# A change to a kernel

A Trainium2 kernel in raw Bass. Each change is traced through the code before it is run; then its result is given, and at the end why.

## The inputs

From the reference program:

~~~python
kernel_name = 'mk_conv_attn_hybrid_d2_conv_nchw384_r4_64b4a9'
~~~

The reference program's inputs, by name, type and shape:

~~~text
x: float32 [32, 96, 28, 28]
L0_conv_gate_w: float32 [96, 4]
L0_conv_gate_b: float32 [4]
L0_conv_w1: float32 [4, 96, 96]
L0_conv_b1: float32 [4, 96]
L0_conv_w2: float32 [4, 96, 96]
L0_conv_b2: float32 [4, 96]
L1_attn_qkv_w: float32 [96, 288]
L1_attn_qkv_b: float32 [288]
L1_attn_proj_w: float32 [96, 96]
L1_attn_proj_b: float32 [96]
L1_attn_lambda_k1: float32 [12, 8]
L1_attn_lambda_v1: float32 [12, 8]
L1_attn_lambda_k2: float32 [12, 8]
L1_attn_lambda_v2: float32 [12, 8]
L1_ffn_W1: float32 [384, 96]
L1_ffn_b1: float32 [384]
L1_ffn_W2: float32 [96, 384]
L1_ffn_b2: float32 [96]
~~~

## The kernel

This version passes the check below. Parts that the changes do not touch are left out, as marked.

~~~python
from contextlib import ExitStack
import numpy as np
import concourse.bass as bass
from concourse import mybir
ALU = mybir.AluOpType
ACT = mybir.ActivationFunctionType
AX = mybir.AxisListType
F32 = mybir.dt.float32
F16 = mybir.dt.float16
BF16 = mybir.dt.bfloat16
I32 = mybir.dt.int32
P = 128
BATCH, C, HW = 32, 96, 784
HALF = HW // 2
TOK = 112
CHUNKS = HW // TOK
CH_A = 4
E = 4
HID = E * C
TILES = HID // P
HEADS, HD = 12, 8
GN_GROUPS = 32
# ... lines 23 to 34 stand in the diff
W1_GS = HID // QGROUPS
W2_GS = C // QGROUPS
# ... lines 37 to 39 left out
GN_EPS = 1e-5
# ... lines 41 to 43 left out
F32_EXPONENT = 0x7F800000
W1_TINY = 1e-30
# ... lines 46 to 52 stand in the diff
    row = np.arange(C)
    same_head = row[:, None] // HD == row[None, :] // HD
# ... lines 55 to 62 left out
    for n in range(PARTS):
        for e in range(E):
            k[n * E + e, K_EXPERT + TILES * E + e] = 1.0
# ... lines 66 to 78 stand in the diff
            k[row, K_SEL + 2 + e] = 1.0
    return k
def wait_count(eng, sem, count):
    if isinstance(count, int) and count <= 0:
        return
    eng.wait_ge(sem, count)
def wait_apart(eng, sem, count, passed):
    eng.wait_ge(sem, count)
    eng.sem_inc(passed, 1)
def build(nc, x, gate_w, gate_b, w1, b1, w2, b2, qkv_w, qkv_b, proj_w, proj_b,
          lk1, lv1, lk2, lv2, W1, fb1, W2, fb2, consts, out):
    with ExitStack() as ctx:
        def sb(name, shape, dt=F32):
            return ctx.enter_context(nc.sbuf_tensor(name, shape, dt))
        def sem(name):
            return ctx.enter_context(nc.semaphore(name))
        ctx.enter_context(nc.allow_non_contiguous_dma(reason="small parameter columns"))
        ctx.enter_context(nc.allow_low_precision(reason="float32 carried as exact parts"))
        S = [ctx.enter_context(nc.psum_tensor(f"slot{k}", [P, 2, 512], F32)) for k in range(4)]
# ... lines 98 to 105 left out
        con = sb("con", [P, K_END])
# ... lines 107 to 120 left out
        differ = sb("differ", [1, 1], mybir.dt.int32)
        ones_b = sb("ones_b", [P, TOK], BF16)
        ones_f = sb("ones_f", [P, P])
        gw = sb("gw", [C, E])
# ... lines 125 to 146 left out
        pow_half = sb("pow_half", [P, CHUNKS])
        big = sb("big", [C + PARTS, BATCH, 2, HW], F16)
        x_all = big[0:C, :, :, :].rearrange("p b s n -> p (b s n)").bitcast(F32).rearrange(
            "p (b n) -> p b n", n=HW)
        y2_all = x_all
        stage = sb("stage", [P, 8 * HW])
        gn_scale = sb("gn_scale", [C, BATCH])
        gn_shift = sb("gn_shift", [C, BATCH])
        w0 = sb("w0", [TOK, BATCH * CHUNKS])
        ymax = sb("ymax", [P, QIMAGES * TILES])
        y2max = sb("y2max", [C, QIMAGES])
# ... lines 158 to 175 stand in the diff
        flags = sb("flags", [P, 2, E])
        flag_tmp = sb("flag_tmp", [P, 2, TILES + 1, E])
        row_flag = sb("row_flag", [P, 2, TILES + 1])
        differ_f = sb("differ_f", [1, 1])
# ... lines 180 to 223 left out
        gate_params = sem("gate_params")
        x_loaded = [sem(f"x_loaded{r}") for r in range(2)]
        ones_ready = sem("ones_ready")
        bigones_ready = sem("bigones_ready")
        setup_T = sem("setup_T")
        setup_dve = sem("setup_dve")
# ... lines 230 to 235 stand in the diff
        wmean_sum = sem("wmean_sum")
        wmean_ready = sem("wmean_ready")
        signs_ready = sem("signs_ready")
        parts_split = sem("parts_split")
# ... lines 240 to 246 stand in the diff
        gn_group = sem("gn_group")
        gn_sq_ready = sem("gn_sq_ready")
        gn_between = sem("gn_between")
        gn_var_ready = sem("gn_var_ready")
        gn_rstd = sem("gn_rstd")
        gn_coef = sem("gn_coef")
        gates_done = sem("gates_done")
        lbias_sum = sem("lbias_sum")
        lbias_ready = sem("lbias_ready")
        lrow_ready = sem("lrow_ready")
        diff_ready = sem("diff_ready")
        geq_ready = sem("geq_ready")
        rank_ready = sem("rank_ready")
        seen_ready = sem("seen_ready")
# ... lines 261 to 270 left out
        xn_lo_ready = sem("xn_lo_ready")
        w1_scaled = sem("w1_scaled")
        z_ready = sem("z_ready")
        h_ready = sem("h_ready")
# ... lines 275 to 334 left out
        x_bcn = x.rearrange("b c h w -> b c (h w)")
        out_bcn = out.rearrange("b c h w -> b c (h w)")
        FIRST, LAST = 4, BATCH
# ... lines 338 to 353 stand in the diff
                i = 2 * m + r
                if load:
                    wait_count(sp, yx_ready, i + 1)
                    sp.dma_start(xs[r][:, :], x_bcn[i + 2]).then_inc(xs_loaded[r], 16)
                if not isinstance(i, int) or i >= 2:
                    sp.wait_ge(t2T_evac, i - 1)
                    sp.dma_start(out_bcn[i - 2], t2T[r][:, :]).then_inc(t2T_stored[r], 16)
# ... lines 361 to 394 left out
            for j in range(QB):
                sp.wait_ge(tail_ready, j + 1)
                sp.dma_start(out_bcn[QIMAGES - QB + j], t2_tail[:, j, :]).then_inc(tail_stored[j % 2], 16)
            for r in range(2):
                sp.wait_ge(tail_stored[r], 16 * (QB // 2))
                sp.wait_ge(o_stored[r], 16 * FINISHED)
        @block.gpsimd
        def _(pool):
            nc.gpsimd.memset(ones_b[:, :], 1.0).then_inc(ones_ready, 1)
            nc.gpsimd.memset(ones_f[:, :], 1.0).then_inc(ones_ready, 1)
            nc.gpsimd.memset(minus_one[:, :], -1.0).then_inc(ones_ready, 1)
# ... lines 406 to 420 stand in the diff
                ins.then_inc(pool_step, 1)
                pool.wait_ge(pool_step, steps[0])
            def bf16_parts(dst, src, rows, width, masks):
# ... lines 424 to 428 left out
                then(nc.gpsimd.tensor_scalar(c, h, masks[:, 1:2], None, ALU.mult))
                then(nc.gpsimd.tensor_tensor(b, b, c, ALU.subtract))
# ... lines 431 to 437 stand in the diff
            gn_power(4)
            rows = slice(0, B_ROWS)
            bf16_parts(b2_parts[:, :], b2r[:, :], rows, C, con[rows, K_PART:K_PART + 2])
            for u in range(5, UNITS):
                gn_power(u)
            def rstd(n, b):
                pool.wait_ge(ln_mean[n], b + 1)
                nc.gpsimd.tensor_tensor(ln_ve[n][:, :], ln_mv[n][:, :, 1], ln_eps[:, :],
                                        ALU.add).then_inc(ln_var[n], 1)
                pool.wait_ge(ln_var[n], b + 1)
                nc.gpsimd.tensor_tensor(ln_rs[n][:, :], ln_ve[n][:, :], pow_half[0:TOK, 0:CHUNKS],
                                        ALU.pow).then_inc(ln_rstd[n], 1)
            def xn_rest(r, i):
                pool.wait_ge(xn_hi_ready, i + 1)
                nc.gpsimd.tensor_tensor(xn_lo[r][:, :], xn[r][:, :], xn_hi[r][:, :],
                                        ALU.subtract).then_inc(xn_lo_ready, 1)
            def step(m, r, next_=True):
                i = 2 * m + r
                if next_:
                    xn_rest(1 - r, i + 1)
                rstd(0, i)
                if not isinstance(i, int) or 0 < i <= QIMAGES:
                    rstd(1, i - 1)
# ... lines 461 to 469 left out
        def _(act):
# ... lines 471 to 491 left out
            act.wait_ge(*CONSTS_SET)
            act.dma_start(projb[0:1, :], proj_b.rearrange("(a n) -> a n", a=1)).then_inc(projb_loaded, 16)
            def squares(u):
# ... lines 495 to 541 stand in the diff
                    wait_count(act, z_ready, 3 * (i - 1))
                    wait_count(act, xn_lo_ready, i - 1)
                else:
                    wait_apart(act, z_ready, 3 * (i - 1), act_passed)
                    wait_apart(act, xn_lo_ready, i - 1, act_passed)
                nc.scalar.activation(xn[r][:, :], xs[r][:, :], ACT.Identity, scale=gn_scale[:, bass.ds(i, 1)],
                                     bias=gn_shift[:, bass.ds(i, 1)]).then_inc(xn_ready, 1)
                wait_apart(act, xn_ready, i + 1, act_passed)
                nc.scalar.copy(xn_hi[r][:, :], xn[r][:, :]).then_inc(xn_hi_ready, 1)
# ... lines 551 to 553 left out
            def step(m, r, experts=True, attend=True, out_=True, ffn=True, next_=True, between=False):
                i = 2 * m + r
                one, other = one_other(r)
                def relu(t):
                    act.wait_ge(z_ready, 3 * i + t + 1)
                    nc.scalar.activation(hT[:, t, :].rearrange("p (a n) -> p a n", a=2),
                                         halves((0, one, 2)[t], P),
                                         ACT.Relu, scale=w1_unit[:, t:t + 1],
                                         bias=b1c[:, t:t + 1]).then_inc(h_ready, 1)
                def exp_kv(q, k, j0, n):
                    act.wait_ge(kv_ready, 2 * (i - 1) + q + 1)
                    nc.scalar.activation(ekv[:, j0:j0 + n, :], chunks(k, n, 256, 2 * C), ACT.Exp,
                                         bias=minus_one[:, :]).then_inc(e_ready, 1)
                if experts:
                    relu(0)
                    relu(1)
                    relu(2)
                if attend:
                    act.wait_ge(x1T_ready, i)
                    nc.scalar.copy(*channels(xh1T[0:C, :], 0)).then_inc(xh1T_ready, 1)
                if out_:
                    act.wait_ge(t2p_ready, i - 1)
                    wait_count(act, t2T_stored[r], 16 * (m - 1))
                    nc.scalar.copy(*channels(t2T[r][:, :], one)).then_inc(t2T_evac, 1)
                if attend:
                    exp_kv(0, other, 0, CH_A)
                    exp_kv(1, 0, CH_A, CHUNKS - CH_A)
                if out_ and ffn:
                    wait_apart(act, x2p_ready, i - 1, act_passed)
                    nc.scalar.copy(*channels(big[0:C, i - 2, 0, :], other)).then_inc(hi_ready, 1)
                if experts and next_:
                    norm_image(m + r, 1 - r, i + 1)
                if between:
                    gate_exps(0)
                    act.wait_ge(signs_ready, 1)
                    nc.scalar.copy(W2last[:, :], W2b[:, TILES - 1, :])
                    gate_exps(1)
                if attend:
                    act.wait_ge(stp_ready, i)
                    nc.scalar.copy(St[:, :], S[one][0:C, 1, 0:C + 1]).then_inc(st_ready, 1)
# ... lines 594 to 600 stand in the diff
                for r in range(2):
                    step(m, r)
            step(LAST // 2 - 1, 0)
            step(LAST // 2 - 1, 1, next_=False)
            step(LAST // 2, 0, experts=False, ffn=False)
            def gelu_tile(g, b, t):
                wait_count(act, parts_ready, 3 * b + t - 2)
                wait_apart(act, y1_ready, 3 * b + t + 1, act_passed)
                nc.scalar.activation(gel[:, t, :].rearrange("p (a n) -> p a n", a=2), halves(t, P),
                                     ACT.Gelu, scale=s1[:, bass.ds(g, 1)]).then_inc(gelu_ready, 1)
            def gelu_hi(b, t, r):
                wait_apart(act, gelu_ready, 3 * b + t + 1, act_passed)
                if t == 0:
                    wait_count(act, y2_ready, b - 1)
                    if not isinstance(b, int):
                        act.sem_inc(act_passed, 1)
# ... lines 617 to 644 left out
        def _(pe):
            mm = nc.tensor.matmul
            def tr(o, i, start=True):
                rows = i.shape[0]
                return mm(o, i, ident[0:rows, 0:rows], start=start, stop=True, is_transpose=True,
                          skip_group_check=True)
            def group_stats(u):
                pe.wait_ge(gn_mv_ready, u + 1)
                mm(S[0][0:C, u % 2, 16:16 + UNIT], con[0:C, K_OWN:K_OWN + C], gn_mv[:, u % 2, :, 0],
                   start=True, stop=True, skip_group_check=True)
                mm(S[0][0:C, u % 2, 0:2 * UNIT], con[0:C, K_GROUP:K_GROUP + C],
                   gn_mv[:, u % 2, :, :].rearrange("p j k -> p (j k)"),
                   start=True, stop=False, skip_group_check=True).then_inc(gn_group, 1)
            def group_between(u):
# ... lines 659 to 719 stand in the diff
                tr(S[2][:, 1, t * C:(t + 1) * C],
                   w2_raw[:, :, :].rearrange("p e d -> p (e d)")[:, t * P:(t + 1) * P])
            tr(S[2][0:C, 1, HID:HID + C + 1], qkvw[:, 0:C])
            for t in range(TILES):
                tr(S[3][0:C, 0, t * P:(t + 1) * P], W1_raw[:, t, :])
            for t in range(TILES):
                tr(S[3][:, 1, t * C:(t + 1) * C], W2_raw[:, t * P:(t + 1) * P])
# ... lines 727 to 760 stand in the diff
                    for h in range(2):
                        ins = mm(S[k][:, h, 0:HALF], w[:, rows], x_part[:, h * HALF:(h + 1) * HALF],
                                 start=n == 0, stop=n == 2, skip_group_check=True)
                ins.then_inc(z_ready, 1)
            def to_channels(k, src, done):
                for j in range(CHUNKS):
                    ins = tr(flat(k)[0:C, j * P:j * P + TOK], src[:, j, :], start=j % CH_A == 0)
                ins.then_inc(done, 1)
# ... lines 769 to 790 left out
            def presences():
                pe.wait_ge(present_ready, 1)
                mm(S[3][:, 1, 0:2 * E], ones_f[0:ROWS, :], seen_e[:, :, :].rearrange("p k e -> p (k e)"),
                   start=True, stop=True, skip_group_check=True).then_inc(counts_ready, 1)
                pe.wait_ge(fold_in, 1)
                pe.wait_ge(parts_split, 2)
# ... lines 797 to 803 stand in the diff
            def y1_max_spread():
                pe.wait_ge(gdiag_ready, 1)
                mm(S[2][:, 1, 0:QGROUPS], ones_f[0:QGROUPS, :], gdiag[:, :], start=True, stop=True).then_inc(gbc, 1)
            def step(m, r, experts=True, attend=True, out_=True, ffn=True, scales=False):
                nonlocal mixed
                i = 2 * m + r
                one, other = one_other(r)
                def kv(q, k, j0, n):
                    for j in range(n):
# ... lines 813 to 819 stand in the diff
                    hidden(0, 0, r)
                    wait_count(pe, ymax_done, 3 * (i - 3) + 2)
                    if isinstance(i, int) and i == 1:
# ... lines 823 to 830 stand in the diff
                    pe.wait_ge(xh1_ready, i)
                    if not experts:
                        pe.wait_ge(ymax_done, 3 * QIMAGES)
                    to_channels(0, xh1, x1T_ready)
                if experts:
                    pe.wait_ge(h_ready, 3 * i + 2)
                if out_:
                    pe.wait_ge(t2_ready, i - 1)
                    to_channels(one, t2, t2p_ready)
# ... lines 840 to 846 stand in the diff
                    wait_count(pe, t2_ready, i - 1)
# ... lines 848 to 860 left out
                if experts:
                    mix(1, 2, r, True, CH_A + 1, CHUNKS - CH_A - 1).then_inc(yx_ready, 1)
                    if attend:
# ... lines 864 to 869 stand in the diff
                        pe.wait_ge(t1_ready, i + 1)
                if attend:
# ... lines 872 to 906 left out
            mixed = None
# ... lines 908 to 941 left out
            def group_scale_2(g):
                pe.wait_ge(g2one_ready, g + 1)
                mm(S[3][0:C, 1, 400:401], ones_f[0:1, 0:C], g2one[:, :], start=True, stop=True,
                   skip_group_check=True).then_inc(g2bc, 1)
# ... lines 946 to 967 left out
        def _(dve):
            V = nc.vector
            links = [0]
            def link(ins):
# ... lines 972 to 1033 stand in the diff
                ins.then_inc(w0_step, 1)
                dve.wait_ge(w0_step, w_links[0])
# ... lines 1036 to 1041 left out
            def first_weights(g):
# ... lines 1043 to 1050 left out
                wlink(V.tensor_tensor(gm[:, 2, :], gm[:, 2, :], gm[:, 3, :], ALU.max))
                wlink(V.tensor_tensor(gm[:, 2, :], gm[:, 2, :], gm[:, 4, :], ALU.subtract))
# ... lines 1053 to 1064 stand in the diff
            link(V.tensor_scalar(w1_unit[:, :].bitcast(I32), w1_max[:, :].bitcast(I32), F32_EXPONENT, None,
                                 ALU.bitwise_and))
            link(V.reciprocal(w1_inv[:, :], w1_unit[:, :]))
            V.tensor_tensor(w1_raw[:, :, :], w1_raw[:, :, :],
                            w1_inv[:, :].rearrange("p (t a) -> p t a", a=1).to_broadcast([P, TILES, C]),
                            ALU.mult).then_inc(w1_scaled, 1)
            V.tensor_tensor(lam_e[:, 2:4], lam[:, 0:4:2], lam[:, 1:4:2], ALU.mult).then_inc(lam_prod, 1)
# ... lines 1072 to 1077 left out
            V.tensor_copy(w2T[:, :, :], S[2][:, 1, 0:TILES * C].rearrange("p (t c) -> p t c", c=C)).then_inc(setup_copied, 1)
            V.tensor_reduce(wsum[0:C, 0, :], S[3][0:C, 0, 0:QGROUPS * W1_GS].rearrange("p (g n) -> p g n", n=W1_GS),
                            AX.X, ALU.add)
            V.tensor_reduce(wsum[:, 1, :], S[3][:, 1, 0:TILES * C].rearrange("p (t c) -> p t c", c=C)[
# ... lines 1082 to 1110 stand in the diff
            dve.wait_ge(counts_ready, 1)
            link(V.tensor_scalar(flags[:, :, :].rearrange("p k e -> p (k e)"), S[3][:, 1, 0:2 * E], 1.0, None, ALU.min))
            link(V.tensor_tensor(flags[:, 0, :], flags[:, 0, :], flags[:, 1, :], ALU.subtract))
            expert = con[:, K_EXPERT:K_EXPERT + (TILES + 1) * E].rearrange("p (t e) -> p t e", e=E)
            for v in range(2):
                fl = flags[:, v, :].rearrange("p (a e) -> p a e", a=1).to_broadcast([P, TILES + 1, E])
                ins = V.tensor_tensor(flag_tmp[:, v, :, :], expert, fl, ALU.mult)
# ... lines 1118 to 1124 stand in the diff
                                None, ALU.mult)
                return V.tensor_tensor(w2s[:, v, :, :], w2T[:, :, :],
# ... lines 1127 to 1132 left out
            dve.wait_ge(w0_ready, 1)
            first_weights_in(1)
            dve.wait_ge(conv_ready, 1)
            mixed = dve.value_load(differ[0:1, 0:1], min_val=0, max_val=1)
            def mask_a(i, k):
                dve.wait_ge(a_ready, i)
                V.tensor_tensor(Am[:, :], S[k][0:C, 0, 0:C], gauss[:, :], ALU.mult).then_inc(am_ready, 1)
# ... lines 1140 to 1172 left out
            def step(m, r, experts=True, attend=True, out_=True, ffn=True, scales=False):
                i = 2 * m + r
                a, f = i - 1, i - 2
                one, other = one_other(r)
# ... lines 1177 to 1337 left out
~~~

## The check

Each version is built for the chip and then run in the instruction-level simulator with its race detector on. The run must end, and the outputs must be finite and agree with the reference within bounds. A version can fail by a data race, a semaphore race, a deadlock, NaN or inf, wrong values, a read of memory that it has not written, or a refusal by the build. The simulator fills memory that was never written with NaN and refuses most reads of bytes that still belong to an earlier tile. The race detector takes semaphore waits and drains, with what follows from them, as order. Queue order serves between TensorE's matmuls and transposes, except in the row-tile case below; on another engine it does not order a compute instruction's write after an earlier compute instruction's read, whatever the distance. It also counts as data races, when nothing orders them, two engines on one PSUM bank and 32-partition quadrant, reads included; two matmuls from different row tiles of one tiling mode into one bank and quadrant; and two Pool instructions in which different Q7 cores both read or both write the same 16 partitions, the cores being counted from each operand's start partition. A wait on an engine's compute instruction covers its earlier compute instructions. Most reads of SBUF or PSUM bytes last written under another tensor's name are refused, padding included.

## Change 1, to the kernel above

~~~diff
--- before.py
+++ after.py
@@ -23,12 +23,16 @@
 GN_C = C // GN_GROUPS
 UNIT = 4
 UNITS = BATCH // UNIT
-GATE = 16
+GATE = 8
 GATES = BATCH // GATE
-ROWS = GATE * E
+G_COLS = GATE * E
+PIECES = [0, 2 * TOK, 4 * TOK, 5 * TOK]
+PIECE = 2 * TOK
+ROWS = len(PIECES) * G_COLS
 PAIRS = [(a, b) for a in range(E) for b in range(a + 1, E)]
-PAIR_ROWS = GATE * len(PAIRS)
-ZW = 2 * ROWS - E
+SIDE = ROWS // 2
+PAIR_ROWS = SIDE // E * len(PAIRS)
+ZW = 2 * G_COLS - E
 QGROUPS = 5
 QB = BATCH // QGROUPS
 QIMAGES = QGROUPS * QB
@@ -46,7 +50,7 @@
 PARTS = 3
 B_ROWS = PARTS * E
 (K_ID, K_GAUSS, K_HEAD, K_GROUP, K_OWN, K_EXPERT, K_PART, K_PART96, K_LAST, K_DIFF, K_RANK, K_SEL, K_END) = np.cumsum(
-    [0, P, C, C, C, C, (TILES + 1) * E, 2, 2, C + 1, PAIR_ROWS, ROWS, 2 + E]).tolist()
+    [0, P, C, C, C, C, (TILES + 1) * E, 2, 2, C + 1, PAIR_ROWS, SIDE, 2 + E]).tolist()
 def shape_constants():
     k = np.zeros((P, K_END), np.float32)
     k[:, K_ID:K_ID + P] = np.eye(P)
@@ -66,13 +70,15 @@
             k[n * E + e, K_PART:K_PART + 2] = n >= 1, n >= 2
         k[C + n, K_PART96:K_PART96 + 2] = n >= 1, n >= 2
     k[0, K_LAST + C] = 1.0
-    for j in range(GATE):
+    for j in range(SIDE // E):
         for n, (a, b) in enumerate(PAIRS):
             pair = j * len(PAIRS) + n
-            k[j * E + a, K_DIFF + pair] = 1.0
-            k[j * E + b, K_DIFF + pair] = -1.0
+            for side in (0, SIDE):
+                k[side + j * E + a, K_DIFF + pair] = 1.0
+                k[side + j * E + b, K_DIFF + pair] = -1.0
             k[pair, K_RANK + j * E + a] = -1.0
             k[pair, K_RANK + j * E + b] = 1.0
+    for j in range(ROWS // E):
         for e in range(E):
             row = j * E + e
             k[row, K_SEL:K_SEL + 2] = e - (E - 1), e - (E - 1) + 1
@@ -158,18 +164,20 @@
         gn_st = sb("gn_st", [C, 2, UNIT, 2, 6])
         gn_mv = sb("gn_mv", [C, 2, UNIT, 2])
         gn_sq = sb("gn_sq", [C, 2, UNIT])
-        gn_var = sb("gn_var", [C, 2, UNIT])
+        gn_nmean = sb("gn_nmean", [C, UNITS, UNIT])
+        gn_var = sb("gn_var", [C, UNITS, UNIT])
+        gn_eps = sb("gn_eps", [C, 1])
         zg = stage[0:C, 1960:1960 + 2 * UNIT * ZW].rearrange("p (a j w) -> p a j w", a=2, w=ZW)
-        sg = sb("sg", [C + 1, GATES, ROWS])
+        sg = sb("sg", [C + 1, GATES, G_COLS])
         lbias = sb("lbias", [ROWS, GATES])
-        lrow = [stage[0:ROWS, g * HW:(g + 1) * HW] for g in range(GATES)]
-        geq = stage[0:PAIR_ROWS, GATES * HW:GATES * HW + HALF].bitcast(BF16)
-        rank_w = sb("rank_w", [PAIR_ROWS, ROWS], BF16)
-        hit = stage[0:ROWS, 4928:4928 + 2 * HALF].bitcast(BF16).rearrange("p (k n) -> p k n", k=4)
-        seen = sb("seen", [ROWS, 2, GATES, 2])
+        lrow = [stage[0:ROWS, g * PIECE:(g + 1) * PIECE] for g in range(GATES)]
+        geq = stage[0:PAIR_ROWS, GATES * PIECE:(GATES + 1) * PIECE].bitcast(BF16).rearrange("p (q n) -> p q n", q=2)
+        rank_w = sb("rank_w", [PAIR_ROWS, SIDE], BF16)
+        hit = stage[0:ROWS, 4928:4928 + PIECE].bitcast(BF16).rearrange("p (k n) -> p k n", k=2)
+        seen = sb("seen", [ROWS, 2, GATES])
         seen_any = sb("seen_any", [ROWS, 2])
         seen_e = sb("seen_e", [ROWS, 2, E])
-        NG = CHUNKS * GATE
+        NG = CHUNKS * 2 * GATE
         ge = stage[0:TOK, 3360:3360 + NG * E].rearrange("p (n e) -> p n e", e=E)
         gm = stage[0:TOK, 3808:3808 + 6 * NG].rearrange("p (k n) -> p k n", k=6)
         gpair = stage[0:TOK, 4480:4480 + 4 * NG].rearrange("p (k n a) -> p k n a", k=2, a=2)
@@ -230,6 +238,7 @@
         w0_step = sem("w0_step")
         pool_step = sem("pool_step")
         fold_in = sem("fold_in")
+        flags_ready = sem("flags_ready")
         wsum_ready = sem("wsum_ready")
         lam_prod = sem("lam_prod")
         lam_exp = sem("lam_exp")
@@ -240,7 +249,11 @@
         projb_loaded = sem("projb_loaded")
         wq_ready = sem("wq_ready")
         bn_ready = sem("bn_ready")
+        x_tail = sem("x_tail")
         unit_gated = sem("unit_gated")
+        gn_nmean_ready = sem("gn_nmean_ready")
+        gn_shifted = sem("gn_shifted")
+        gn_shares = sem("gn_shares")
         setup_copied = sem("setup_copied")
         w0_ready = sem("w0_ready")
         gn_mv_ready = sem("gn_mv_ready")
@@ -338,16 +351,19 @@
         N_GATE_PARAMS = 3
         TWO_ONES = float(np.frombuffer(np.array([1.0, 1.0], np.float16).tobytes(), np.float32)[0])
         N_PARAMS = 17
-        CONSTS_SET = (ones_ready, 8)
+        CONSTS_SET = (ones_ready, 9)
         @block.sync
         def _(sp):
             for r in range(2):
                 sp.dma_start(x_all[:, 4 * r:4 * r + 4, :],
                              x_bcn[4 * r:4 * r + 4].rearrange("b c n -> c b n")).then_inc(x_loaded[r], 16)
-            for u in range(2, UNITS):
+            for u in range(2, UNITS - 1):
                 sp.wait_ge(x_loaded[u % 2], 16 * (u // 2))
                 sp.dma_start(x_all[:, u * UNIT:(u + 1) * UNIT, :],
                              x_bcn[u * UNIT:(u + 1) * UNIT].rearrange("b c n -> c b n")).then_inc(x_loaded[u % 2], 16)
+            for b, before, done in ((BATCH - 4, x_loaded[1], x_loaded[1]), (BATCH - 2, x_loaded[0], x_tail)):
+                sp.wait_ge(before, 16 * (UNITS // 2 - (before is x_loaded[1])))
+                sp.dma_start(x_all[:, b:b + 2, :], x_bcn[b:b + 2].rearrange("b c n -> c b n")).then_inc(done, 16)
             for r in range(2):
                 sp.dma_start(xs[r][:, :], x_bcn[r]).then_inc(xs_loaded[r], 16)
             def step(m, r, load=True):
@@ -406,15 +422,33 @@
             nc.gpsimd.memset(ln_eps[:, :], LN_EPS).then_inc(ones_ready, 1)
             nc.gpsimd.memset(pow_half[:, :], -0.5).then_inc(ones_ready, 1)
             nc.gpsimd.memset(projb[:, :], 0.0).then_inc(ones_ready, 1)
+            nc.gpsimd.memset(gn_eps[:, :], GN_EPS).then_inc(ones_ready, 1)
             pool.wait_ge(ones_ready, CONSTS_SET[1] - 2)
             nc.gpsimd.memset(xh1T[C:C + 1, :], 1.0).then_inc(ones_ready, 1)
             nc.gpsimd.memset(zg[:, :, :, :].rearrange("p a j w -> p (a j w)"), 0.0).then_inc(ones_ready, 1)
+            pool.wait_ge(gate_params, 16 * N_GATE_PARAMS)
             pool.wait_ge(*CONSTS_SET)
             nc.gpsimd.memset(big[C:C + PARTS, 0:QIMAGES, 0, :].bitcast(F32), TWO_ONES).then_inc(bigones_ready, 1)
             def gn_power(u):
+                b0 = u * UNIT
+                scale, shift = gn_scale[:, b0:b0 + UNIT], gn_shift[:, b0:b0 + UNIT]
+                gwv = gw[:, :].rearrange("p (a e) -> p a e", a=1).to_broadcast([C, UNIT, E])
+                def each(v):
+                    return v.rearrange("p (n a) -> p n a", a=1).to_broadcast([C, UNIT, E])
                 pool.wait_ge(gn_var_ready, u + 1)
-                nc.gpsimd.tensor_tensor(gn_scale[:, u * UNIT:(u + 1) * UNIT], gn_var[:, u % 2, :],
-                                        pow_half[0:C, 0:UNIT], ALU.pow).then_inc(gn_rstd, 1)
+                nc.gpsimd.tensor_tensor(scale, gn_var[:, u, :], pow_half[0:C, 0:UNIT],
+                                        ALU.pow).then_inc(gn_rstd, 1)
+                pool.wait_ge(gn_rstd, u + 1)
+                if u >= 2:
+                    pool.wait_ge(unit_gated, u - 1)
+                nc.gpsimd.tensor_tensor(zg[:, u % 2, :, G_COLS - E:G_COLS], gwv, each(scale),
+                                        ALU.mult).then_inc(gn_coef, 1)
+                pool.wait_ge(gn_nmean_ready, u + 1)
+                nc.gpsimd.tensor_tensor(shift, gn_nmean[:, u, :], scale, ALU.mult).then_inc(gn_shifted, 1)
+                pool.wait_ge(gn_shifted, u + 1)
+                g, j0 = b0 // GATE, b0 % GATE * E
+                nc.gpsimd.tensor_tensor(sg[0:C, g, j0:j0 + UNIT * E].rearrange("p (j e) -> p j e", e=E), gwv,
+                                        each(shift), ALU.mult).then_inc(gn_shares, 1)
             steps = [0]
             def then(ins):
                 steps[0] += 1
@@ -431,7 +465,6 @@
                 nc.gpsimd.tensor_copy(dst, b).then_inc(parts_split, 1)
             for u in range(4):
                 gn_power(u)
-            pool.wait_ge(gate_params, 16 * N_GATE_PARAMS)
             pool.wait_ge(params_loaded, 16 * N_PARAMS)
             rows = slice(C, C + PARTS)
             bf16_parts(W1b[rows, :], fb1r[rows, :], rows, HID, con[rows, K_PART96:K_PART96 + 2])
@@ -495,47 +528,47 @@
                 act.wait_ge(gn_group, u + 1)
                 nc.scalar.activation(gn_sq[:, u % 2, :], S[0][0:C, u % 2, 16:16 + UNIT],
                                      ACT.Square).then_inc(gn_sq_ready, 1)
-            def logit_rows(g, h):
-                act.wait_ge(gates_done, 2 * g + h + 1)
-                if h == 0:
-                    act.wait_ge(lbias_ready, g + 1)
-                nc.scalar.activation(lrow[g][:, h * HALF:(h + 1) * HALF], S[1][0:ROWS, h, 0:HALF], ACT.Identity,
+                act.wait_ge(gn_between, u + 1)
+                nc.scalar.activation(gn_var[:, u, :], S[0][0:C, u % 2, 1:2 * UNIT:2], ACT.Identity,
+                                     bias=gn_eps[:, :]).then_inc(gn_var_ready, 1)
+                nc.scalar.activation(gn_nmean[:, u, :], S[0][0:C, u % 2, 0:2 * UNIT:2], ACT.Copy,
+                                     scale=-1.0).then_inc(gn_nmean_ready, 1)
+            def logit_rows(g):
+                act.wait_ge(lbias_sum, g + 1)
+                nc.scalar.copy(lbias[:, g:g + 1], S[0][0:ROWS, 1, 24:25]).then_inc(lbias_ready, 1)
+                act.wait_ge(gates_done, g + 1)
+                act.wait_ge(lbias_ready, g + 1)
+                nc.scalar.activation(lrow[g][:, :], S[1][0:ROWS, g % 2, 0:PIECE], ACT.Identity,
                                      bias=lbias[:, g:g + 1]).then_inc(lrow_ready, 1)
-            def logit_bias(g):
-                act.wait_ge(lbias_sum, g + 1)
-                nc.scalar.copy(lbias[:, g:g + 1], S[0][0:ROWS, 0, 24:25]).then_inc(lbias_ready, 1)
             def gate_exps(g):
                 for n in range(2):
                     act.wait_ge(gate_exp_in, 2 * g + n + 1)
                     o = (ge[:, :, :], gm[:, 5, :])[n]
                     nc.scalar.activation(o, o, ACT.Exp).then_inc(gate_exp, 1)
-            for u in range(4):
-                squares(u)
+            squares(0)
+            squares(1)
+            logit_rows(0)
+            squares(2)
+            squares(3)
+            logit_rows(1)
+            squares(4)
             act.wait_ge(setup_T, 1)
             nc.scalar.activation(wqT[:, :], S[2][0:C, 1, HID:HID + C + 1], ACT.Copy,
                                  scale=float(HD) ** -0.5).then_inc(wq_ready, 1)
             nc.scalar.activation(lam_e[:, 0:2], S[2][0:C, 0, 400:402], ACT.Exp).then_inc(lam_exp, 1)
-            act.wait_ge(gn_group, 5)
-            logit_bias(0)
-            squares(4)
-            logit_rows(0, 0)
-            logit_rows(0, 1)
             squares(5)
+            logit_rows(2)
             act.wait_ge(wmean_ready, 1)
             for g in range(QGROUPS):
                 cols = slice(g * W1_GS, (g + 1) * W1_GS)
                 nc.scalar.activation(W1b[0:C, cols], S[3][0:C, 0, cols], ACT.Sign, bias=wmean[0:C, 0, g:g + 1])
+            squares(6)
             for g in range(QGROUPS):
                 cols = slice(g * W2_GS, (g + 1) * W2_GS)
                 ins = nc.scalar.activation(
                     W2b[:, :, cols], S[3][:, 1, 0:TILES * C].rearrange("p (t c) -> p t c", c=C)[:, :, cols],
                     ACT.Sign, bias=wmean[:, 1, g:g + 1])
             ins.then_inc(signs_ready, 1)
-            squares(6)
-            squares(7)
-            logit_bias(1)
-            logit_rows(1, 0)
-            logit_rows(1, 1)
             def norm_image(m, r, i):
                 act.wait_ge(xs_loaded[r], 16 * (m + 1))
                 if isinstance(i, int):
@@ -594,7 +627,10 @@
                     act.wait_ge(rp_ready, i)
                     nc.scalar.copy(R[:, :], S[one][0:C + 1, 0, 0:C]).then_inc(r_ready, 1)
             norm_image(0, 0, 0)
-            step(0, 0, attend=False, out_=False, between=True)
+            norm_image(0, 1, 1)
+            squares(7)
+            logit_rows(3)
+            step(0, 0, attend=False, out_=False, between=True, next_=False)
             for i in range(1, FIRST):
                 step(i // 2, i % 2, out_=i >= 2)
             with act.Fori(FIRST // 2, LAST // 2 - 1) as m:
@@ -659,61 +695,67 @@
                 pe.wait_ge(gn_sq_ready, u + 1)
                 mm(S[0][0:C, u % 2, 1:2 * UNIT:2], con[0:C, K_GROUP:K_GROUP + C], gn_sq[:, u % 2, :],
                    start=False, stop=True, skip_group_check=True).then_inc(gn_between, 1)
-            def gate_image(b, h):
-                j = b % GATE
-                o = ROWS - E - E * j
-                return mm(S[1][0:ROWS, h, 0:HALF], zg[:, b // UNIT % 2, b % UNIT, o:o + ROWS],
-                          x_all[:, b, h * HALF:(h + 1) * HALF], start=j == 0, stop=j == GATE - 1,
-                          skip_group_check=True)
-            def logit_shift(g):
-                mm(S[0][0:ROWS, 0, 24:25], sg[:, g, :], ones_f[0:C + 1, 0:1],
-                   start=True, stop=True, skip_group_check=True).then_inc(lbias_sum, 1)
-            def pair_differences(g, h):
-                pe.wait_ge(lrow_ready, 2 * g + h + 1)
-                mm(S[2][0:PAIR_ROWS, h, 0:HALF], con[0:ROWS, K_DIFF:K_DIFF + PAIR_ROWS],
-                   lrow[g][:, h * HALF:(h + 1) * HALF], start=True, stop=True,
-                   skip_group_check=True).then_inc(diff_ready, 1)
-            def ranks(g, h):
-                pe.wait_ge(geq_ready, 2 * g + h + 1)
-                mm(S[2][0:ROWS, h, 0:HALF], rank_w[:, :], geq[:, h * HALF:(h + 1) * HALF],
-                   start=True, stop=True, skip_group_check=True).then_inc(rank_ready, 1)
+            def gate_unit(u):
+                g = u // 2
+                pe.wait_ge(gn_coef, u + 1)
+                if u % 2 == 0 and g >= 2:
+                    pe.wait_ge(lrow_ready, g - 1)
+                for j in range(UNIT):
+                    k = u % 2 * UNIT + j
+                    o = G_COLS - E - E * k
+                    for p, first in enumerate(PIECES):
+                        ins = mm(S[1][p * G_COLS:(p + 1) * G_COLS, g % 2, 0:PIECE],
+                                 zg[:, u % 2, j, o:o + G_COLS], x_all[:, u * UNIT + j, first:first + PIECE],
+                                 start=k == 0, stop=k == GATE - 1, skip_group_check=True)
+                ins.then_inc(unit_gated, 1)
+                if u % 2 == 1:
+                    pe.wait_ge(gn_shares, u + 1)
+                    for p in range(len(PIECES)):
+                        ins = mm(S[0][p * G_COLS:(p + 1) * G_COLS, 1, 24:25], sg[:, g, :], ones_f[0:C + 1, 0:1],
+                                 start=True, stop=True, skip_group_check=True)
+                    ins.then_inc(lbias_sum, 1)
+                    pe.wait_ge(unit_gated, u + 1)
+                    pe.sem_inc(gates_done, 1)
+            def pair_differences(g):
+                pe.wait_ge(lrow_ready, g + 1)
+                wait_count(pe, geq_ready, g)
+                for q in range(2):
+                    rows = slice(q * SIDE, (q + 1) * SIDE)
+                    ins = mm(S[2][0:PAIR_ROWS, 0, q * PIECE:(q + 1) * PIECE], con[rows, K_DIFF:K_DIFF + PAIR_ROWS],
+                             lrow[g][rows, :], start=True, stop=True, skip_group_check=True)
+                ins.then_inc(diff_ready, 1)
+            def ranks(g):
+                pe.wait_ge(geq_ready, g + 1)
+                wait_count(pe, seen_ready, g)
+                for q in range(2):
+                    ins = mm(S[2][q * SIDE:(q + 1) * SIDE, 1, 0:PIECE], rank_w[:, :], geq[:, q, :],
+                             start=True, stop=True, skip_group_check=True)
+                ins.then_inc(rank_ready, 1)
             def logit_tokens(g):
-                for c in range(CHUNKS):
-                    ins = tr(S[3][0:TOK, g, g * 16 + c * ROWS:g * 16 + (c + 1) * ROWS],
-                             lrow[g][:, c * TOK:(c + 1) * TOK], start=c == 0)
+                pe.wait_ge(lrow_ready, 2 * g + 2)
+                for b in range(2):
+                    for c, o, rows in ((0, 0, 3 * G_COLS), (1, 3 * G_COLS, ROWS)):
+                        o += 16 * g + b * 7 * G_COLS
+                        ins = tr(S[3][0:TOK, g, o:o + rows], lrow[2 * g + b][0:rows, c * TOK:(c + 1) * TOK],
+                                 start=b == 0 and c == 0)
                 ins.then_inc(ltok_ready, 1)
-            def gate_unit(u, last_of_batch=False):
-                pe.wait_ge(gn_coef, u + 1)
-                if u == UNITS // GATES:
-                    pe.wait_ge(lrow_ready, 2)
-                if not last_of_batch:
-                    for j in range(UNIT):
-                        for h in range(2):
-                            ins = gate_image(u * UNIT + j, h)
-                        if j == 0:
-                            group_stats(u + 1)
-                        if j == 1:
-                            group_between(u + 1)
-                    ins.then_inc(unit_gated, 1)
-                    return
-                for h in range(2):
-                    ins = gate_image(u * UNIT, h)
-                if u + 1 < UNITS:
-                    group_stats(u + 1)
-                for h in range(2):
-                    for j in range(1, UNIT):
-                        ins = gate_image(u * UNIT + j, h)
-                    ins.then_inc(gates_done, 1)
-                    if h == 0 and u + 1 < UNITS:
-                        group_between(u + 1)
+            def unit(u, differ_of=None):
+                group_stats(u)
+                if differ_of is not None:
+                    pair_differences(differ_of)
+                group_between(u)
+                if differ_of is not None:
+                    ranks(differ_of)
+                gate_unit(u)
             pe.wait_ge(gate_params, 16 * N_GATE_PARAMS)
             pe.wait_ge(*CONSTS_SET)
-            group_stats(0)
-            group_between(0)
-            for u in range(3):
-                gate_unit(u)
+            unit(0)
+            unit(1)
+            unit(2, 0)
+            unit(3)
             pe.wait_ge(params_loaded, 16 * N_PARAMS)
             pe.wait_ge(w1_scaled, 1)
+            pe.wait_ge(seen_ready, 1)
             for t in range(TILES):
                 tr(S[2][0:C, 0, t * P:(t + 1) * P], w1_raw[:, t, :])
             for t in range(TILES):
@@ -727,34 +769,16 @@
             pe.wait_ge(lam_prod, 1)
             mm(S[2][0:C, 0, 400:402], con[0:C, K_HEAD:K_HEAD + C], lam_e[:, 2:4],
                start=True, stop=True, skip_group_check=True).then_inc(setup_T, 1)
-            pe.wait_ge(gn_coef, 4)
-            logit_shift(0)
-            gate_unit(3, last_of_batch=True)
+            unit(4)
             pe.wait_ge(wsum_ready, 1)
             mm(S[3][0:C, 0, 400:400 + QGROUPS], ones_f[0:C, 0:C], wsum[0:C, 0, :], start=True, stop=True,
                skip_group_check=True)
             mm(S[3][:, 1, 400:400 + QGROUPS], ones_f[:, :], wsum[:, 1, :], start=True, stop=True,
                skip_group_check=True).then_inc(wmean_sum, 1)
-            gate_unit(4)
             pe.wait_ge(setup_copied, 1)
-            for h in range(2):
-                pair_differences(0, h)
-            for h in range(2):
-                ranks(0, h)
-            gate_unit(5)
-            pe.wait_ge(signs_ready, 1)
-            logit_tokens(0)
-            gate_unit(6)
-            pe.wait_ge(gn_coef, 8)
-            pe.wait_ge(lbias_ready, 1)
-            logit_shift(1)
-            gate_unit(7, last_of_batch=True)
-            pe.wait_ge(seen_ready, 2)
-            for h in range(2):
-                pair_differences(1, h)
-            logit_tokens(1)
-            for h in range(2):
-                ranks(1, h)
+            unit(5, 1)
+            unit(6, 2)
+            unit(7)
             def hidden(t, k, r):
                 rows = slice(t * P, (t + 1) * P)
                 for n, (w, x_part) in enumerate(((w1_hi, xn_hi[r]), (w1_hi, xn_lo[r]), (w1_lo, xn_hi[r]))):
@@ -797,7 +821,6 @@
                 pe.wait_ge(projb_loaded, 16)
                 pe.wait_ge(conv_ready, 1)
                 pe.wait_ge(bigones_ready, 1)
-                return pe.value_load(differ[0:1, 0:1], min_val=0, max_val=1)
             def y1_max_row():
                 pe.wait_ge(gmax_ready, 1)
                 tr(S[2][0:QGROUPS, 0, 0:P], gmax1[:, :]).then_inc(gmaxT, 1)
@@ -813,7 +836,20 @@
                         ins = mm(chunks(k, n, 256, 2 * C)[:, j, :], xh1T[:, (j0 + j) * TOK:(j0 + j + 1) * TOK],
                                  qkvw[:, C:3 * C], start=True, stop=True, skip_group_check=True)
                     ins.then_inc(kv_ready, 1)
-                if experts:
+                if isinstance(i, int) and i == 0:
+                    pe.wait_ge(xn_lo_ready, 1)
+                    pe.wait_ge(lbias_ready, GATES)
+                    hidden(0, 0, r)
+                    pair_differences(GATES - 1)
+                    hidden(1, one, r)
+                    ranks(GATES - 1)
+                    pe.wait_ge(signs_ready, 1)
+                    for g in range(2):
+                        logit_tokens(g)
+                    pe.wait_ge(seen_ready, GATES)
+                    hidden(2, 2, r)
+                    pe.wait_ge(h_ready, 1)
+                elif experts:
                     pe.wait_ge(xn_lo_ready, i + 1)
                     wait_count(pe, t1_ready, i)
                     wait_count(pe, ymax_done, 3 * (i - 3) + 1)
@@ -823,8 +859,6 @@
                         pe.wait_ge(gate_exp_in, 3)
                     hidden(1, one, r)
                     wait_count(pe, ymax_done, 3 * (i - 3) + 3)
-                    if isinstance(i, int) and i == 0:
-                        pe.wait_ge(seen_ready, 4)
                     hidden(2, 2, r)
                     pe.wait_ge(h_ready, 3 * i + 1)
                 if attend:
@@ -840,7 +874,7 @@
                 if experts:
                     pe.wait_ge(h_ready, 3 * i + 3)
                     if mixed is None:
-                        mixed = presences()
+                        presences()
                     mix(1, 2, r, True, 0, 2)
                 if attend:
                     pe.wait_ge(xh1T_ready, i)
@@ -864,6 +898,7 @@
                         pe.wait_ge(f_ready, 2 * i)
                     if isinstance(i, int) and i == 0:
                         pe.wait_ge(parts_ready0, 1)
+                        mixed = pe.value_load(differ[0:1, 0:1], min_val=0, max_val=1)
                     with pe.If(mixed):
                         mix(0, 0, r, False, 0, CH_A)
                         mix(0, 0, r, False, CH_A, CHUNKS - CH_A).then_inc(d_ready, 1)
@@ -972,62 +1007,32 @@
                 links[0] += 1
                 ins.then_inc(setup_dve, 1)
                 dve.wait_ge(setup_dve, links[0])
-            def bn_images(u, images):
-                for j in images:
+            def bn_unit(u):
+                dve.wait_ge(x_loaded[u % 2], 16 * (u // 2 + 1))
+                for j in range(UNIT):
+                    if u == UNITS - 1 and j == UNIT - 2:
+                        dve.wait_ge(x_tail, 16)
                     for h in range(2):
                         ins = V.bn_stats(gn_st[:, u % 2, j, h, :],
                                          x_all[:, u * UNIT + j, h * HALF:(h + 1) * HALF])
-                return ins
-            def bn_unit(u):
-                dve.wait_ge(x_loaded[u % 2], 16 * (u // 2 + 1))
-                if u:
-                    bn_images(u, range(UNIT // 2))
-                    gn_variance(u - 1)
-                    ins = bn_images(u, range(UNIT // 2, UNIT))
-                else:
-                    ins = bn_images(u, range(UNIT))
                 ins.then_inc(bn_ready, 1)
-                if u:
-                    gn_coefs(u - 1)
+                wait_count(dve, gn_group, u - 1)
                 dve.wait_ge(bn_ready, u + 1)
                 for j in range(UNIT):
                     ins = V.bn_aggr(gn_mv[:, u % 2, j, :], gn_st[:, u % 2, j, :, :].rearrange("p h k -> p (h k)"))
                 ins.then_inc(gn_mv_ready, 1)
-            def gn_variance(u):
-                dve.wait_ge(gn_between, u + 1)
-                V.tensor_scalar(gn_var[:, u % 2, :], S[0][0:C, u % 2, 1:2 * UNIT:2], GN_EPS, None,
-                                ALU.add).then_inc(gn_var_ready, 1)
-            def gn_coefs(u):
-                g, bank = u * UNIT // GATE, S[0][0:C, u % 2, 0:2 * UNIT]
-                b0 = u * UNIT
-                if u >= 2:
-                    dve.wait_ge(unit_gated, u - 1 - (u - 2 >= 3))
-                    if u - 2 >= 3:
-                        dve.wait_ge(gates_done, 2)
-                dve.wait_ge(gn_rstd, u + 1)
-                scale = gn_scale[:, b0:b0 + UNIT]
-                link(V.scalar_tensor_tensor(gn_shift[:, b0:b0 + UNIT], bank[:, 0:2 * UNIT:2], -1.0, scale,
-                                            ALU.mult, ALU.mult))
-                gwv = gw[:, :].rearrange("p (a e) -> p a e", a=1).to_broadcast([C, UNIT, E])
-                def each(v):
-                    return v.rearrange("p (n a) -> p n a", a=1).to_broadcast([C, UNIT, E])
-                V.tensor_tensor(zg[:, u % 2, :, ROWS - E:ROWS], gwv, each(scale), ALU.mult)
-                j0 = b0 % GATE * E
-                V.tensor_tensor(sg[0:C, g, j0:j0 + UNIT * E].rearrange("p (j e) -> p j e", e=E), gwv,
-                                each(gn_shift[:, b0:b0 + UNIT]), ALU.mult).then_inc(gn_coef, 1)
             def pairs_compared(g):
-                for h in range(2):
-                    dve.wait_ge(diff_ready, 2 * g + h + 1)
-                    V.tensor_scalar(geq[:, h * HALF:(h + 1) * HALF], S[2][0:PAIR_ROWS, h, 0:HALF], 0.0, None,
-                                    ALU.is_ge).then_inc(geq_ready, 1)
+                dve.wait_ge(diff_ready, g + 1)
+                wait_count(dve, rank_ready, g)
+                V.tensor_scalar(geq[:, :, :].rearrange("p q n -> p (q n)"), S[2][0:PAIR_ROWS, 0, 0:2 * PIECE], 0.0, None,
+                                ALU.is_ge).then_inc(geq_ready, 1)
             def ranks_seen(g):
-                wait_count(dve, seen_ready, 2 * g)
-                for h in range(2):
-                    dve.wait_ge(rank_ready, 2 * g + h + 1)
-                    for k in range(2):
-                        ins = V.tensor_scalar(hit[:, 2 * h + k, :], S[2][0:ROWS, h, 0:HALF], con[0:ROWS, K_SEL + k:K_SEL + k + 1],
-                                              None, ALU.is_equal, ALU.max, accum_out=seen[:, k, g, h:h + 1])
-                    ins.then_inc(seen_ready, 1)
+                wait_count(dve, seen_ready, g)
+                dve.wait_ge(rank_ready, g + 1)
+                for k in range(2):
+                    ins = V.tensor_scalar(hit[:, k, :], S[2][0:ROWS, 1, 0:PIECE], con[0:ROWS, K_SEL + k:K_SEL + k + 1],
+                                          None, ALU.is_equal, ALU.max, accum_out=seen[:, k, g:g + 1])
+                ins.then_inc(seen_ready, 1)
             w_links = [0]
             def wlink(ins):
                 w_links[0] += 1
@@ -1053,12 +1058,20 @@
                 V.tensor_tensor(gm[:, 5, :], gm[:, 2, :], gm[:, 1, :], ALU.mult).then_inc(gate_exp_in, 1)
                 dve.wait_ge(gate_exp, 2 * g + 2)
                 wlink(V.tensor_scalar(gm[:, 0, :], gm[:, 5, :], 1.0, None, ALU.add))
-                V.reciprocal(w0[:, g * NG:(g + 1) * NG].rearrange("p (j c) -> p c j", c=CHUNKS),
-                             gm[:, 0, :].rearrange("p (c j) -> p c j", j=GATE)).then_inc(w0_ready, 1)
+                of_images = w0[:, g * NG:(g + 1) * NG].rearrange("p (b j c) -> p b c j", b=2, c=CHUNKS)
+                found = gm[:, 0, :].rearrange("p (b k j) -> p b k j", b=2, j=GATE)
+                V.reciprocal(of_images[:, :, 0:6:2, :], found[:, :, 0:3, :])
+                V.reciprocal(of_images[:, :, 1:7:2, :], found[:, :, 3:6, :])
+                V.reciprocal(of_images[:, :, 6, :], found[:, :, 6, :]).then_inc(w0_ready, 1)
             dve.wait_ge(*CONSTS_SET)
             dve.wait_ge(gate_params, 16 * N_GATE_PARAMS)
-            for u in range(4):
-                bn_unit(u)
+            bn_unit(0)
+            bn_unit(1)
+            V.tensor_copy(rank_w[:, :], con[0:PAIR_ROWS, K_RANK:K_RANK + SIDE])
+            bn_unit(2)
+            pairs_compared(0)
+            bn_unit(3)
+            ranks_seen(0)
             dve.wait_ge(params_loaded, 16 * N_PARAMS)
             link(V.tensor_reduce(w1_max[:, :], w1_raw[:, :, :], AX.X, ALU.max, apply_absolute_value=True))
             link(V.tensor_scalar(w1_max[:, :], w1_max[:, :], W1_TINY, None, ALU.max))
@@ -1082,29 +1095,28 @@
                 :, :, 0:QGROUPS * W2_GS].rearrange("p t (g n) -> p g t n", n=W2_GS),
                             AX.XY, ALU.add).then_inc(wsum_ready, 1)
             bn_unit(5)
+            pairs_compared(1)
             dve.wait_ge(wmean_sum, 1)
             V.tensor_scalar(wmean[0:C, 0, :], S[3][0:C, 0, 400:400 + QGROUPS], -1.0 / (W1_GS * C), None, ALU.mult)
             V.tensor_scalar(wmean[:, 1, :], S[3][:, 1, 400:400 + QGROUPS], -1.0 / (W2_GS * HID), None,
                             ALU.mult).then_inc(wmean_ready, 1)
-            V.tensor_copy(rank_w[:, :], con[0:PAIR_ROWS, K_RANK:K_RANK + ROWS])
+            ranks_seen(1)
             bn_unit(6)
-            pairs_compared(0)
+            pairs_compared(2)
             bn_unit(7)
+            ranks_seen(2)
             V.memset(W1b[0:C, QGROUPS * W1_GS:HID], 0.0)
             V.memset(W2b[:, :, QGROUPS * W2_GS:C], 0.0)
             V.tensor_scalar(qkvw[C:C + 1, C:3 * C], qkvw[C:C + 1, C:3 * C], 1.0, None, ALU.add)
             link(V.tensor_tensor(lam_e[:, 2:3], lam_e[:, 0:1], lam_e[:, 1:2], ALU.subtract))
-            gn_variance(7)
             link(V.tensor_scalar(lam_e[:, 3:4], lam_e[:, 2:3], LAMBDA_INIT, None, ALU.add))
             link(V.tensor_scalar(lam_e[:, 2:3], lam_e[:, 3:4], -1.0, 1.0, ALU.mult, ALU.add))
             V.tensor_scalar(gauss[:, :], con[0:C, K_GAUSS:K_GAUSS + C], lam_e[:, 2:3], None,
                             ALU.mult).then_inc(fold_in, 1)
-            gn_coefs(7)
-            ranks_seen(0)
-            pairs_compared(1)
-            ranks_seen(1)
-            dve.wait_ge(seen_ready, 4)
-            link(V.tensor_reduce(seen_any[:, :], seen[:, :, :, :].rearrange("p k g h -> p k (g h)"), AX.X, ALU.max))
+            pairs_compared(3)
+            ranks_seen(3)
+            dve.wait_ge(seen_ready, GATES)
+            link(V.tensor_reduce(seen_any[:, :], seen[:, :, :], AX.X, ALU.max))
             V.tensor_tensor(seen_e[:, :, :], seen_any[:, :].rearrange("p (k a) -> p k a", a=1).to_broadcast([ROWS, 2, E]),
                             con[0:ROWS, K_SEL + 2:K_SEL + 2 + E].rearrange("p (a e) -> p a e", a=1).to_broadcast(
                                 [ROWS, 2, E]), ALU.mult).then_inc(present_ready, 1)
@@ -1118,7 +1130,7 @@
             link(ins)
             V.tensor_reduce(differ_f[:, :], flags[0:1, 0, :], AX.X, ALU.max, apply_absolute_value=True)
             link(V.tensor_reduce(row_flag[:, :, :], flag_tmp[:, :, :, :], AX.X, ALU.add))
-            V.tensor_copy(differ[:, :], differ_f[:, :])
+            V.tensor_copy(differ[:, :], differ_f[:, :]).then_inc(flags_ready, 1)
             dve.wait_ge(parts_split, 2)
             def flagged(v):
                 V.tensor_scalar(bias2_parts[:, v, :], b2_parts[:, :], row_flag[0:B_ROWS, v, TILES:TILES + 1],
~~~

### Trace

1. Hunks in order.
- Constants: GATE=8, GATES=4, G_COLS=32, PIECE=224, ROWS=128, SIDE=64, PAIR_ROWS=16·6=96, ZW=60.
- `shape_constants`: K_RANK is 64 wide; K_DIFF is repeated on rows 0..63 and 64..127; K_SEL covers 128 rows.
- Buffers: new `gn_nmean`, `gn_eps`; `gn_var` per unit; `zg`, `lrow`, `geq`, `hit` re-cut in `stage`; `sg`, `rank_w`, `seen` reshaped.
- New semaphores: `flags_ready`, `x_tail`, `gn_nmean_ready`, `gn_shifted`, `gn_shares`.
- SP: CONSTS_SET 9; unit 7 loads as two DMAs.
- Pool: `gn_eps` memset; `gn_power` writes `scale`, `zg`, `shift`, `sg`; the `gate_params` wait moves up.
- ACT: variance and mean read from S[0]; `logit_rows` reads S[0] bank 1 and S[1] bank g%2; new order.
- PE: `gate_unit`, `pair_differences`, `ranks`, `logit_tokens` rewritten (S[0] to S[3]); gate 3 moves into step 0; `value_load` moves.
- DVE: `gn_variance`, `gn_coefs` and their waits removed; comparisons per gate; `w0` re-indexed.

2. Shapes. `lrow` takes stage columns 0..896, `geq` 896..1120 (448 bf16, two halves of 224), `zg` 1960..2440, `hit` 4928..5152. None overlap. NG=7·16=112, as before. Pieces end at 224, 448, 672, 784=HW. `o = 28 - 4k` runs 28..0, so `o+32` is at most 60=ZW. All new Pool operands are in SBUF. The writer of `sg` row 96 is in lines left out.

3. `ones_ready`. Seven memsets precede `wait_ge(ones_ready, 9 - 2)`; `xh1T` and `zg` bring it to 9. ACT waits CONSTS_SET before `squares`, which covers `gn_eps`.

4. Loads. `x_loaded[0]` counts units 0, 2, 4, 6 to 64. `x_loaded[1]` counts units 1, 3, 5 to 48; the DMA for b=28 waits for 48 and raises it to 64. The DMA for b=30 waits `x_loaded[0]` 64 and raises `x_tail`. `bn_unit(7)` waits 16·4=64, then `x_tail` 16 at j=2. Each semaphore has one DMA in flight, so no count can be met by another transfer.

5. DVE statistics. Does `bn_aggr(u)` overwrite `gn_mv[u%2]` under `group_stats(u-2)`? `wait_count(dve, gn_group, u - 1)` waits for exactly that matmul. `bn_stats(u)` overwrites `gn_st[u%2]`, read by `bn_aggr(u-2)`; the wait `bn_ready >= u` in `bn_unit(u-1)` is on a later DVE instruction and covers it.

6. S[0], PE against ACT.
- `group_stats(2)` rewrites bank 0, last read by `gn_nmean(0)`. `gate_unit(1)` waited `gn_shares >= 2`, and Pool had waited `gn_nmean_ready >= 2`. Ordered.
- The same wait protects the column-24 writes into bank 1 at odd u.
- `group_stats(3)` against the `lbias` copy of g=0: `pair_differences(0)` waited `lrow_ready >= 1`.
- `group_stats(5)` against the copy of g=1: `group_between(4)` waited `gn_sq_ready >= 5`, and `squares(4)` follows `logit_rows(1)`. u=7 is covered likewise through `squares(6)`.
- `hidden(0, 0, r)` in step 0 follows `lbias_ready >= 4`.

7. Pool. `zg[u%2]` is rewritten after `unit_gated >= u-1`, now raised by every unit. `scale` and `shift` are read after `gn_rstd` and `gn_shifted`. All operands start at partition 0, so the same cores serve them; the rows 96..98 work touches other partitions.

8. `gate_unit`. The four matmuls per image share K=96 from partition 0 and write partitions 0, 32, 64, 96: column tiles, each with its own quadrant and its own `start` at k=0. The Trainium skill, "PSUM — Partial Sum Buffer", allows column tiles in one bank and treats groups in different quadrants as independent. Bank g%2 is reused at g=2, 3 after `lrow_ready >= g-1`. `gates_done` is raised after `unit_gated >= u+1`, a completion wait; nothing to fault.

9. `pair_differences(0)`, reached in `unit(2, 0)`. Are its two matmuls ordered?
- q=0: `con[0:64, ...]` and `lrow[0][0:64, :]`, output `S[2][0:96, 0, 0:224]`.
- q=1: `con[64:128, ...]` and `lrow[0][64:128, :]`, output `S[2][0:96, 0, 224:448]`.

Both have K=64 and M=96, the same tiling. The Trainium skill, "TensorE: Matmul & The Clock Gate", says the row tile follows the partition at which `lhsT` and `rhs` start, so these are row tiles 0 and 64. Both write bank 0 of S[2], quadrants 0 to 2. The waits on `lrow_ready` and `geq_ready` stand before the loop; only the last matmul carries `then_inc(diff_ready, 1)`, and nothing waits between q=0 and q=1. The PSUM page of the skill states that different row tiles cannot access one bank at the same time and that software must synchronise them; disjoint columns do not help. The check withholds queue order across row tiles and counts this pair. The old form used rows 0..63 only, into banks h=0 and h=1. This is a data race on every schedule, repeated for g=1, 2, 3.

10. Is step 9 reached? DVE runs `bn_unit` 0 to 2, needing `gn_group >= 1`. ACT runs `squares(0)`, `squares(1)`, then `logit_rows(0)`, which needs `lbias_sum` and `gates_done` at 1 from `gate_unit(1)`. That needs `gn_power(1)`, fed by `squares(1)`. No cycle appears, and PE arrives at the pair.

11. `ranks`. Both matmuls take K=96 from partition 0 and write partitions 0..63 and 64..127 of bank 1: column tiles on disjoint quadrants. `rank_w` is copied before `pairs_compared(0)`, so `geq_ready >= 1` covers it. `geq` is rewritten after `rank_ready >= g`. The setup transposes into S[2] follow `seen_ready >= 1`; `unit(5, 1)` follows `setup_copied`, and what that covers depends partly on lines left out.

12. Later progress. `wmean_ready` comes after `pairs_compared(1)`, which needs `lrow_ready >= 2` and `bn_unit(5)`, both earlier. `squares(6)` then feeds `group_between(6)`. `norm_image(0, 1, 1)` has integer counts of 0 on `z_ready` and `xn_lo_ready`, which are skipped. These waits can all be met.

13. `logit_tokens`. c=0 takes pieces 0..2, first halves: chunks 0, 2, 4. c=1 takes pieces 0..3, second halves: chunks 1, 3, 5, 6. The reciprocals place k=0..2 at `0:6:2`, k=3..5 at `1:7:2`, k=6 at 6, which matches. The last column is 16+224+96+128=464, inside the bank. All transposes start at partition 0, after `signs_ready`.

14. `differ`. PE loads it after `parts_ready0`; the producer of that count and any waiter on `flags_ready` are in lines left out.

15. Weighing. Steps 2 to 8 and 11 to 13 close, and no printed operand breaks a hardware rule. One fault is certain: the two row-tile matmuls of `pair_differences` into bank 0 of S[2], first met in `unit(2, 0)`, before the places that rest on unseen lines in steps 11 and 14. The version is expected to build and then fail with a data race on that PSUM bank.

Verdict before the run: it fails with a data race (chance of passing: 7 in 100).

### Result

The version failed with a data race.

~~~text
PsumBankConflict: PSUM bank conflict (core 0): PE WRITE(slot2) and the earlier PE WRITE(slot2) both use PSUM bank 4, partitions 0-31, and nothing orders them: the earlier instruction is PE instruction #45 and engine PE is only synchronized with PE instructions through #42. PSUM collision: two Tensor Engine matmuls from different row tiles (stationary operands at SBUF partitions 0 and 64, tiling mode 64x128) write the same PSUM bank quadrant (partitions 0-95 and 0-95) without ordering. The PE array runs different row tiles of one tiling mode concurrently; on trn2 this is NRT error 1004 (PSUM_COLLISION) at 4 or more fp32 columns per matmul and silently wrong sums at 1-2 columns.
Prior Instruction I-1144 :  PE Matmult wait:S[lrow_ready]>=1 out=[dt.float32@slot2_set:[[1024, 96], [1, 224]]] in=[dt.float32@stage_set:[[6272, 64], [1, 224]], dt.float32@con_set+629:[[795, 64], [1, 96]]] start_tensor_calc=True stop_tensor_calc=True tile_size=(64, 128) tile_position=(0, 0) 
Current Instruction I-1145 :  PE Matmult out=[dt.float32@slot2_set+224:[[1024, 96], [1, 224]]] in=[dt.float32@stage_set+401408:[[6272, 64], [1, 224]], dt.float32@con_set+51509:[[795, 64], [1, 96]]] start_tensor_calc=True stop_tensor_calc=True tile_size=(64, 128) tile_position=(64, 0)  update:S[diff_ready]++1
~~~

## Trying a fix

Step 9 found it: I-1144 and I-1145 are q=0 and q=1 of `pair_differences(0)`, stationary at partitions 0 and 64, both writing slot2's bank 4, partitions 0-95. Only q=1 updates `diff_ready`. A completion wait between them suffices; `ranks` occupies the slot's other bank.

~~~diff
--- before.py
+++ after.py
@@ -722,7 +722,8 @@
                 for q in range(2):
                     rows = slice(q * SIDE, (q + 1) * SIDE)
-                    ins = mm(S[2][0:PAIR_ROWS, 0, q * PIECE:(q + 1) * PIECE], con[rows, K_DIFF:K_DIFF + PAIR_ROWS],
-                             lrow[g][rows, :], start=True, stop=True, skip_group_check=True)
-                ins.then_inc(diff_ready, 1)
+                    mm(S[2][0:PAIR_ROWS, 0, q * PIECE:(q + 1) * PIECE], con[rows, K_DIFF:K_DIFF + PAIR_ROWS],
+                       lrow[g][rows, :], start=True, stop=True, skip_group_check=True).then_inc(diff_ready, 1)
+                    if q == 0:
+                        pe.wait_ge(diff_ready, 2 * g + 1)
             def ranks(g):
                 pe.wait_ge(geq_ready, g + 1)
@@ -1023,5 +1024,5 @@
                 ins.then_inc(gn_mv_ready, 1)
             def pairs_compared(g):
-                dve.wait_ge(diff_ready, g + 1)
+                dve.wait_ge(diff_ready, 2 * g + 2)
                 wait_count(dve, rank_ready, g)
                 V.tensor_scalar(geq[:, :, :].rearrange("p q n -> p (q n)"), S[2][0:PAIR_ROWS, 0, 0:2 * PIECE], 0.0, None,
~~~

The q=1 matmul now starts after q=0 has completed. `diff_ready` rises twice per gate, so PE waits for 2g+1 and DVE for 2g+2; the next gate's increments follow `geq_ready`, hence the DVE wait. The PE wait depends only on its own issued matmul, so it adds no cycle. The main risk is a later fault, likely in the `S[2]` reuse at `unit(5, 1)`, whose ordering against ACT's `lam_exp` read rests on left-out waits. Chance of passing: 77 in 100.

The patched version passed the check.

The patched version passed, which bears out the completion wait and both new counts; it was not run on a chip. The patch cures the fault and keeps the change's layout and banks. It gives up the overlap of the two row tiles, since PE now waits at q=0 for every gate. The forecast's worry about `unit(5, 1)` was a guess at left-out waits; the check found no fault there.

## Why change 1 failed

The rule is in the message and in the Trainium skill, "PSUM — Partial Sum Buffer": different row tiles of one tiling mode must not write one bank and quadrant without synchronisation, whatever the columns. Before the change `pair_differences` read rows 0..63 only, a single row tile, so queue order was enough. By the same page a chip meets the fault too, with error 1004; each matmul here writes 224 fp32 columns.

The trace in hindsight. Step 9 decided it, and the run reports the pair it named. Step 10's claim that PE reaches the pair is confirmed by the first run. Steps 2 (`sg` row 96), 11 (`setup_copied`) and 14 (`differ`, `parts_ready0`) rested on left-out lines. The patched version leaves those lines unchanged, so the simulator finds no fault there; that settles nothing about the chip. Step 14 also places any waiter on `flags_ready` in lines left out. That semaphore is new in this change and unchanged lines cannot name it, so a waiter would stand in the diff; there is none. The trace named no second fault, and the patched version showed none.

To carry over. When a change splits a matmul into pieces whose operands start at different SBUF partitions, such as 0 and 64, check that no two row tiles of one tiling mode write the same PSUM bank and quadrant, unless the later one waits for the earlier one's completion. Disjoint columns of one bank and quadrant do not separate them.
